# A change to a kernel

A Trainium2 kernel in raw Bass. Each change is traced through the code before it is run; then its result is given, and at the end why.

## The inputs

From the reference program:

~~~python
kernel_name = 'mk_decoder_preln_d1_seqx_r8_393b5d'
~~~

The reference program's inputs, by name, type and shape:

~~~text
x: float32 [16, 128, 256]
ctx_512: float32 [16, 128, 64]
L0_attn_Wq: float32 [256, 2048]
L0_attn_Wk: float32 [256, 512]
L0_attn_Wv: float32 [256, 512]
L0_attn_Wo: float32 [2048, 256]
L0_attn_lam: float32 [16]
L0_xattn_Wq: float32 [2048, 256]
L0_xattn_w_kc_q: float32 [16, 128, 192]
L0_xattn_w_kc_kv: float32 [16, 128, 64]
L0_xattn_W_qr: float32 [16, 192, 64]
L0_xattn_W_kr: float32 [16, 64, 64]
L0_xattn_Wo: float32 [256, 2048]
L0_ffn_gate_w: float32 [16, 256]
L0_ffn_w1: float32 [16, 352, 256]
L0_ffn_w2: float32 [16, 256, 176]
L0_ffn_shared_w1: float32 [704, 256]
L0_ffn_shared_w2: float32 [256, 352]
~~~

## The kernel

This version passes the check below. Parts that the changes do not touch are left out, as marked.

~~~python
import concourse.bass as bass
from concourse import mybir
from contextlib import ExitStack
B, S, DM = 16, 128, 256
KT = DM // 128
CB = 4
NC = B // CB
CW = CB * S
H, HG = 16, 4
NG = H // HG
UN = B
WINDOW = 64
QH = S // 2
SW = HG * S * 3 // 4
# ... lines 15 to 17 left out
XQ, XC = 192, 64
XT = HG * XQ // 128
XP = HG // 2
E, EI, SI, TOPK = 16, 176, 352, 6
# ... lines 22 to 25 left out
RB_QR = RB_KCQ + HG * XQ
# ... lines 27 to 50 left out
def expert_rows(tile):
    at, end = 128 * tile, 128 * tile + 128
    while at < end:
        e = at // EI
        to = min(end, EI * (e + 1))
        yield e, at - 128 * tile, to - 128 * tile
        at = to
def spread_dmas(g):
    return sum(len(list(expert_rows(c_tile(g, t)))) for t in range(SH_N if g == 0 else 0, TG))
def wait(eng, sem, value):
    if isinstance(value, int) and value <= 0:
        return
    eng.wait_ge(sem, value)
def decoder_kernel(nc, x, ctx_in, in_wqk, in_wv, in_wo, in_lam, in_taba, in_rawb, in_tabb, in_kvtab,
# ... lines 65 to 68 left out
    def sem(name):
        return ctx.enter_context(nc.semaphore(name))
    def sb(stack, name, shape, dt=f32):
        return stack.enter_context(nc.sbuf_tensor(name, shape, dt))
    with ctx:
# ... lines 74 to 84 left out
        idb = sb(ctx, "idb", [128, 128], bf16)
        maskf = sb(ctx, "maskf", [128, 128])
        maskb = sb(ctx, "maskb", [128, SW], bf16)
# ... lines 88 to 105 left out
        taba = sb(am, "taba", [128, 6, S])
        ktmp = sb(am, "ktmp", [128, 2, CW])
# ... lines 108 to 112 left out
        qab = sb(am, "qab", [128, 2, 2, HG, CW])
        ea = sb(am, "ea", [128, 2, 2, HG * S])[:, :, :, 0:SW]
        kva = sb(am, "kva", [128, 2, 3, CW])
# ... lines 116 to 168 left out
        ps = ctx.enter_context(nc.psum_tensor("ps", [128, 8, 512], f32))
        def bank(n):
            return ps[:, n, :]
        def quads(ap):
            return ap.rearrange("p (h k) -> p h k", k=S)
# ... lines 174 to 178 left out
        ln_tp, ln_f = sem("ln_transposed"), sem("ln_feature_major")
        ln_h, ln_l, ln_l2 = sem("ln_high"), sem("ln_low_first_tile"), sem("ln_low_second_tile")
        a_raw, a_tab = sem("a_raw_loaded"), sem("a_tables_loaded")
        a_wvl, a_wld = sem("a_wv_loaded"), sem("a_weights_loaded")
# ... lines 183 to 189 stand in the diff
        a_df, a_re, a_dd = sem("a_difference"), sem("a_clipped"), sem("a_denominator")
        a_cb, a_dn = sem("a_norm_ready"), sem("a_weights_normed")
        a_tp, a_pt, a_pv = sem("a_transposed"), sem("a_pt_ready"), sem("a_pv")
        a_woh, a_wol, a_ol = sem("a_wo_high"), sem("a_wo_low"), sem("a_o_low")
# ... lines 194 to 209 left out
        c_z, c_g, c_u = sem("c_gate_constants"), sem("c_gate_done"), sem("c_up_done")
        c_cd, c_cw = sem("c_comb_stored"), [sem("c_comb_spread_even"), sem("c_comb_spread_odd")]
        c_sg, c_hs, c_h = sem("c_silu"), sem("c_silu_comb"), sem("c_hidden_ready")
        c_hr, c_l = sem("c_hidden_high"), sem("c_hidden_low")
# ... lines 214 to 222 stand in the diff
                   ("final", 12, 0): [("prep", 0)], ("final", 12, 1): [("prep", 1)],
                   ("final", 13, 0): [("prep", 2)], ("final", 13, 1): [("prep", 3)], ("final", 13, 2): [("prep", 4)],
                   ("final", 14, 0): [("prep", 5)], ("final", 14, 1): [("ln", 5, 0)], ("final", 14, 2): [("ln", 5, 1)],
# ... lines 226 to 240 left out
        def bcast(tab):
            return tab.unsqueeze(1).broadcast_to([128, CB, S])
# ... lines 243 to 256 left out
        def b_split(ap, h):
            first, at = b_rows(h)
            return [ap[:, first:first + 2, :, at:at + 64],
                    ap[:, 4 + first // 2, :, at:at + 64].rearrange("p k (j a) -> p j k a", j=2)]
# ... lines 261 to 265 left out
        def b_slot(u, s, final=False):
# ... lines 267 to 293 left out
        A_S, B_S = [ps[:, 0:2, :], ps[:, 2:4, :]], ps[:, 0:2, 0:XP * S].rearrange("q i (p k) -> q i p k", k=S)
        def early(ap):
            return ap[..., 0:XP * QH].rearrange("... (p k) -> ... p k", k=QH)
        def late(ap):
            return ap[..., XP * QH:SW].rearrange("... (p k) -> ... p k", k=S)
        def a_blocks(ap):
            return [early(ap)[..., p, :] for p in range(XP)] + [late(ap)[..., p, :] for p in range(XP)]
        def by_head(ap):
            return ap.rearrange("p h (b q) -> p b h q", b=2)
        def by_block(ap):
            return ap.rearrange("p (b h q) -> p b h q", b=2, q=QH)
        PTB, OB, YB, PJ, QRB = 4, 5, 6, 7, 7
        C_G, C_U, C_X = [2, 3], [4, 5], [6, 7]
        def ln_bank(c, kt):
            return 2 * (c % 2) + kt
        def ex_before(g, c, t):
            if c < 0:
                g, c = g - 1, c + NC
            if isinstance(g, int) and g <= 0:
# ... lines 313 to 320 left out
        def _(sp):
            for c in range(NC):
# ... lines 323 to 328 left out
                if c == 1:
                    sp.dma_start(taba[:, :, :], in_taba).then_inc(a_tab, 16)
                    for at in (0, QH):
                        sp.dma_start(maskf[at:at + QH, 0:QH], mask[0:QH, 0:QH]).then_inc(s_mask, 16)
                        sp.dma_start(masku[at:at + QH, :], mask[QH:S, :]).then_inc(s_mask, 16)
                    sp.dma_start(wv[:, :, :], in_wv).then_inc(a_wvl, 16)
            sp.dma_start(nlam[:, :], in_lam).then_inc(a_wld, 16)
            sp.dma_start(wo[:, :, :], in_wo).then_inc(a_wld, 16)
            for g in range(NG):
                if g < NG - 1:
# ... lines 339 to 348 stand in the diff
            sp.wait_ge(a_vf, NG * NC)
            sp.wait_ge(a_pf, NG * NC * AW)
            sp.wait_ge(a_k, NG * NC)
            sp.dma_start(kvin[:, :, :], ctx_in.rearrange("b p d -> p b d")).then_inc(b_ctx, 16)
            sp.dma_start(kvtab[:, :, :], in_kvtab).then_inc(b_ctx, 16)
            for at in (0, 64):
                sp.dma_start(tabb[at:at + 64, 0, :, :], in_tabb[0:64, 0]).then_inc(b_ctx, 16)
                sp.dma_start(tabb[at:at + 32, 1, :, :], in_tabb[96:128, 0]).then_inc(b_ctx, 16)
                sp.dma_start(tabb[at + 32:at + 64, 1, :, :], in_tabb[0:32, 1]).then_inc(b_ctx, 16)
                sp.dma_start(tabb[at:at + 32, 2, :, :], in_tabb[64:96, 0]).then_inc(b_ctx, 16)
                sp.dma_start(tabb[at + 32:at + 64, 2, :, :], in_tabb[32:64, 1]).then_inc(b_ctx, 16)
            sp.wait_ge(s_cst2, 2)
            sp.dma_start(gw[:, :, 0:E], in_gate).then_inc(c_gws, 16)
            def cross(taken):
                sp.wait_ge(b_if, taken + 1)
                for at in range(0, 128, 32):
                    to = at + 32 if at % 64 == 0 else at - 32
                    sp.dma_start(qsw[to:to + 32, :, :], qcs[at:at + 32, 0:2, 1, :]).then_inc(b_sw, 16)
# ... lines 367 to 383 left out
            def store_comb(r):
                sp.wait_ge(c_cc, 1)
                for j in range(CB):
                    at = CW * r + S * j
                    sp.dma_start(comb_d[:, at:at + S], combt[E * j:E * (j + 1), r, :]).then_inc(c_cd, 16)
            def spread(g, c):
# ... lines 390 to 393 left out
                wait(sp, c_hs, 0 if (g, c) == (0, 0) else ex_before(g, c - 1, 0))
# ... lines 395 to 414 left out
        def _(pe):
# ... lines 416 to 448 left out
            def a_project(g_to, c, item, fresh, turns=1):
                if turns > 1:
                    wait(pe, a_pf, item + 1 - turns)
                elif item == AV + 1:
                    pe.wait_ge(a_vf, (g_to * NC + c) + 1)
                elif item == 0 and AV == AN - 1:
                    pe.wait_ge(a_vf, g_to * NC + c)
                else:
                    wait(pe, a_pf, (g_to * NC + c) * AW + a_tile(item))
                to = PJ - (item % turns if turns > 1 else 0)
                if item == AV:
                    for j in range(CB):
                        tok = slice(S * (CB * c + j), S * (CB * c + j + 1))
                        for kt in range(KT):
                            last = pe.matmul(quads(bank(to))[:, j, :], xnf[:, kt, tok],
                                             wv[:, kt, bass.ds(g_to * 128, 128)], start=kt == 0, stop=kt == KT - 1)
                else:
                    if fresh:
                        pe.wait_ge(a_lo, g_to * AW + (a_tile(item) + 1))
                    t = slice(128 * a_tile(item), 128 * a_tile(item) + 128)
                    last = three_pass(bank(to), lambda kt: wah[:, kt, t], lambda kt: wal[:, kt, t], c)
                last.then_inc(a_pj, 1)
            def a_unit(g, u, first=False, final=False, drain=False):
                n, c, j = g * UN + u, u // CB, u % CB
                def slot(s):
                    if not drain and (j, s) in A_SLOT and not (final and c == NC - 1):
# ... lines 475 to 477 left out
                        if first and not ahead and A_SLOT[j, s] == 0:
                            ln_ready(c + 1)
                        a_project(g + 1 if ahead else g, (c + 1) % NC, A_SLOT[j, s], ahead)
                    for what in A_EXTRA.get((a_part(first, final, drain), u, s), []):
# ... lines 482 to 489 left out
                        else:
                            ahead = [i for k, i in A_SLOT.items() if k <= (j, s)]
                            if final and c == NC - 1:
                                ahead = []
                            pe.wait_ge(a_pf, (g * NC + (c + 1)) * AW + len([i for i in ahead if i != AV]))
# ... lines 495 to 504 left out
                    for kt in range(KT):
                        ln_turn(2, kt, OB + kt)
                if not drain:
# ... lines 508 to 527 stand in the diff
                    pe.wait_ge(a_dn, n - 1)
                    wait(pe, a_pt, n - 2)
                    if first and u == 2:
                        pe.wait_ge(ln_h, 2 * 2 + KT)
                    if first and u == 2:
                        pe.wait_ge(a_ptz, 1)
                    for p in range(XP):
                        pe.transpose(quads(bank(PTB))[0:QH, p, :], early(ea[:, u % 2, 0, :])[:, p, :], idf[:, :])
                    for p in range(XP):
                        last = pe.transpose(quads(bank(PTB))[:, XP + p, :], late(ea[:, u % 2, 0, :])[:, p, :], idf[:, :])
                    last.then_inc(a_tp, 1)
                slot(1)
                if two:
                    w = (u - 2) % UN
                    pe.wait_ge(a_pt, n - 1)
                    wait(pe, a_ol, n - 2)
                    pe.matmul(bank(OB), quads(kva[:, (w // CB) % 2, 2, :])[:, w % CB, :],
                              pt[:, u % 2, :, :], start=True, stop=True).then_inc(a_pv, 1)
                if not (first and u < 3):
# ... lines 547 to 549 left out
                    wait(pe, a_y, n - 3)
                    for h in range(HG):
                        for i, (o_, w_) in enumerate(((oah, woh), (oah, wol), (oal, woh))):
                            last = pe.matmul(ps[:, YB, 0:DM], o_[:, (u - 3) % 2, h, :], w_[:, h, :],
                                             start=h == 0 and i == 0, stop=h == HG - 1 and i == 2)
                    last.then_inc(a_wo, 1)
                slot(2)
            def b_prep(g_to, t, bk):
                pe.wait_ge(b_raw_s, g_to * 16 + 16)
                if t < HG:
# ... lines 560 to 564 left out
                for k in range(XT // 2):
                    for h, a, w, row in b_segments(XT // 2 * (t - HG) + k):
                        p, i = h // 2, h % 2
                        at = RB_QR + 2 * p * 2 * XQ + XQ * i + a
                        last = pe.matmul(bk[row:row + w, 128 * k:128 * (k + 1)], raw_b[:, at:at + w],
                                         raw_b[:, RB_KR + 128 * p:RB_KR + 128 * (p + 1)], start=True, stop=True)
                return last
            def b_contract(g_to, c, n, steps):
                q = g_to * NC + c
                pe.wait_ge(b_rp, XT // 2 * q + (1 if steps[0] == 0 else 3))
                if steps[0] == 0:
                    wait(pe, b_if, n - 1)
                    wait(pe, b_qs, q)
# ... lines 578 to 587 left out
            def b_do(g_to, c, what, n):
                kind, t = what
                bk = bank(2 + n_par(n))
                wait(pe, b_if, n - 1)
                if kind == "prep":
                    b_prep(g_to, t, bk).then_inc(b_it, 1)
                    return
                if kind == "qr":
                    b_contract(g_to, c, n, (1, 2)).then_inc(b_it, 1)
                    return
                if kind == "qb":
                    if c == 0:
                        pe.wait_ge(b_if, prep_of(g_to, t) + 1)
# ... lines 601 to 616 left out
            def b_unit(g, u, first=False, final=False, drain=False):
                n, c, j = g * UN + u, u // CB, u % CB
                def slot(s):
# ... lines 620 to 638 left out
                    for what in b_slot(u, s, final):
                        ahead = c == NC - 1 or what[0] == "prep"
                        g_to = g + 1 if ahead and what[0] != "wco" else g
# ... lines 642 to 644 left out
                if not drain:
# ... lines 646 to 648 left out
                    wait(pe, b_ex, n)
                    for p in range(XP):
                        for i in range(2):
                            for q in range(2):
                                d, at = slice(64 * i, 64 * i + 64), S * j + 64 * q
# ... lines 654 to 657 left out
                if two:
                    pe.wait_ge(b_dn, n - 1)
                    wait(pe, b_pt, n - 2)
# ... lines 661 to 664 left out
                if not (first and u < 3):
# ... lines 666 to 668 left out
                    wait(pe, b_y, n - 3)
# ... lines 670 to 674 left out
                if two:
                    w = (u - 2) % UN
                    pe.wait_ge(b_pt, n - 1)
                    wait(pe, b_ol, n - 2)
# ... lines 679 to 687 left out
            def c_gate(g, k, c, t):
# ... lines 689 to 691 left out
                if isinstance(g, int) and g == 0 and t == 0:
                    ln_ready(2 * NC + c)
                wait(pe, c_sg, v - 1)
                three_pass(bank(C_G[k % 2]), lambda kt: wch[:, t, 128 * kt:128 * (kt + 1)],
                           lambda kt: wcl[:, t, 128 * kt:128 * (kt + 1)], c).then_inc(c_g, 1)
            def c_up(g, k, c, t):
                v = g * (NC * TG) + k
                wait(pe, c_h, v - 1)
                three_pass(bank(C_U[k % 2]), lambda kt: wch[:, t, 256 + 128 * kt:384 + 128 * kt],
                           lambda kt: wcl[:, t, 256 + 128 * kt:384 + 128 * kt], c).then_inc(c_u, 1)
            def c_logits():
                pe.wait_ge(c_gws, 16)
                pe.wait_ge(ln_h, 3 * NC * KT)
                for kt in range(KT):
                    for c in range(NC):
                        last = pe.matmul(ps[EQ * c:EQ * (c + 1), C_X[0], :], gw[:, kt, :], xnf[:, kt, CW * c:CW * (c + 1)],
                                         start=kt == 0, stop=kt == KT - 1, skip_group_check=True)
                last.then_inc(c_lg, 1)
            def c_token_major():
                pe.wait_ge(c_lt, 1)
                for j in range(CB):
                    last = pe.transpose(quads(bank(C_X[1]))[:, j, :], glt[:, S * j:S * (j + 1)], idf[:, :])
# ... lines 714 to 721 left out
            for c in range(len(A_START)):
# ... lines 723 to 725 left out
                    ln_ready(0)
                for item in A_START[c]:
                    if item == AV:
# ... lines 729 to 734 stand in the diff
                a_unit(0, u, first=True)
            for g in range(1, NG - 1):
                for u in range(UN):
# ... lines 738 to 760 left out
            def c_down(v, par, g, c, t):
                pe.wait_ge(c_l, v + 1)
                begin, end = c_ends(g, c, t)
                if begin:
                    wait(pe, c_y, c_runs(g, c, t))
                for j in range(CB):
                    for i, (h_, w_) in enumerate(((hhh, wch), (hhh, wcl), (hhl, wch))):
                        last = pe.matmul(ps[:, j // 2, DM * (j % 2):DM * (j % 2 + 1)],
                                         h_[:, par, S * j:S * (j + 1)], w_[:, t, 2 * KT * 128:RC_T],
                                         start=begin and j % 2 == 0 and i == 0, stop=end and i == 2,
                                         skip_group_check=True)
                last.then_inc(c_dn, 1)
            def c_unit(g, k, c, t, before):
                v = g * (NC * TG) + k
                first = isinstance(g, int) and g == 0
# ... lines 776 to 805 left out
        def _(dve):
            def ln_stats(m):
# ... lines 808 to 821 left out
                dve.tensor_scalar(veps[:, CB * c:CB * (c + 1)], mv[:, CB * c:CB * (c + 1), 1], LN_EPS, None,
                                  ALU.add).then_inc(ln_var, 1)
            def ln_norm(m):
                c = m % NC
                dve.wait_ge(ln_rs, m + 1)
                wait(dve, ln_tp, 2 * (m - 2) + 2)
                for j in range(CB):
                    b = CB * c + j
                    last = dve.tensor_scalar(xnt[:, c % 2, j, :], x_sb[:, b, :], mv[:, b, 0:1], rstd[:, b:b + 1],
                                             ALU.subtract, ALU.mult)
                last.then_inc(ln_xt, 1)
            def ln_low(m):
                tok = slice(CW * (m % NC), CW * (m % NC + 1))
# ... lines 835 to 846 left out
            def a_take(g_to, c, item, turns=1):
                chunk = g_to * NC + c
                if item == AV:
                    return
# ... lines 851 to 857 stand in the diff
                                                 taba[at:at + 64, 3, :].unsqueeze(1).broadcast_to([64, CB, S]),
                                                 ALU.mult)
# ... lines 860 to 868 stand in the diff
                if i == 0:
                    dve.wait_ge(b_ctx, 16 * 12)
                    for d in (0, half):
                        dve.tensor_tensor(kvt[:, :, d:d + half], kvin[:, :, half - d:XC - d],
                                          kvtab[:, 1, d:d + half].unsqueeze(1).broadcast_to([128, B, half]),
                                          ALU.mult).then_inc(b_kv, 1)
                elif i == 1:
                    dve.wait_ge(a_pv, NG * UN - CB)
                    dve.tensor_tensor(kvr[:, :, 0, :], kvin[:, :, :],
                                      kvtab[:, 0, :].unsqueeze(1).broadcast_to([128, B, XC]), ALU.mult).then_inc(b_kv, 1)
                else:
                    dve.wait_ge(b_kv, 3)
                    dve.tensor_tensor(kvr[:, :, 0, :], kvr[:, :, 0, :], kvt[:, :, :], ALU.add).then_inc(b_kv, 1)
# ... lines 882 to 886 left out
            def a_ratio(n, par):
                dve.wait_ge(a_r2, n + 1)
                dve.tensor_tensor(ratio[:, par, :], rec2[:, par, :], sums[:, par, 0:4], ALU.mult).then_inc(a_rt, 1)
            def a_rho(n, par, g):
                dve.wait_ge(a_rt, n + 1)
                dve.tensor_tensor(rho[:, par, :], ratio[:, par, :], nlams[:, bass.ds(g * HG, HG)], ALU.mult)\
                   .then_inc(a_rh, 1)
            def a_diff(n, par):
                dve.wait_ge(a_rh, n + 1)
                for h, (e0, e1) in enumerate(zip(a_blocks(ea[:, par, 0, :]), a_blocks(ea[:, par, 1, :]))):
                    last = dve.scalar_tensor_tensor(out=e0, in0=e1, scalar=rho[:, par, h:h + 1], in1=e0,
                                                    op0=ALU.mult, op1=ALU.add)
                last.then_inc(a_df, 1)
            def a_den(n, par):
                dve.wait_ge(a_re, n + 1)
                dve.scalar_tensor_tensor(out=den[:, par, :], in0=sums[:, par, 0:4], scalar=DIFF_EPS,
                                         in1=rsum[:, par, :], op0=ALU.mult, op1=ALU.add).then_inc(a_dd, 1)
# ... lines 904 to 906 left out
            def add_x(b, done, n, added):
                dve.wait_ge(done, n + 1)
                dve.tensor_tensor(x_sb[:, b, :], ps[:, YB, 0:DM], x_sb[:, b, :], ALU.add).then_inc(added, 1)
            def a_unit(g, u, first=False, final=False, drain=False):
# ... lines 911 to 913 left out
                def slot(s):
                    if not drain and (j, s) in A_SLOT and not (final and c == NC - 1):
# ... lines 916 to 932 left out
                if not (first and u < 3) and not (drain and u >= 3):
                    dve.wait_ge(a_o, n - 2)
                    wait(dve, a_wo, n - 4)
# ... lines 936 to 939 left out
                if not drain:
                    dve.wait_ge(a_sc, n + 1)
                    wait(dve, a_ex, n - 1)
# ... lines 943 to 1004 left out
            def b_unit(g, u, first=False, final=False, drain=False):
                n = g * UN + u
                def slot(s):
                    if drain:
                        return
                    for what in b_slot(u, s, final):
                        to = ("qr", (u // CB + 1) % 2) if what[0] == "qr" else what
# ... lines 1012 to 1014 left out
                if not (first and u < 3) and not (drain and u >= 3):
                    dve.wait_ge(b_o, n - 2)
                    wait(dve, b_wo, n - 4)
# ... lines 1018 to 1020 left out
                if not drain:
                    dve.wait_ge(b_sc, n + 1)
                    wait(dve, b_ex, n - 1)
                    dve.tensor_reduce(negmax[:, u % 2, 0:HG].rearrange("q (i p) -> q i p", i=2), B_S, axis=AX.X,
                                      op=ALU.max, negate=True).then_inc(b_mx, 1)
                if not (first and u < 1) and not (drain and u >= 1):
                    par = (u - 1) % 2
                    dve.wait_ge(b_ex, n)
                    wait(dve, b_dn, n - 2)
                    dve.reciprocal(rsum[:, par, :], sums[:, par, 0:HG]).then_inc(b_rs, 1)
# ... lines 1031 to 1065 left out
            def gate_take():
                dve.wait_ge(c_lm, 1)
                src = ps[:, C_X[1], :].rearrange("p (j c e) -> p c j e", j=CB, c=NC)[:, :, :, 0:E]
                step(dve.tensor_copy(gl[:, :, :].rearrange("p (c j) e -> p c j e", j=CB), src))
            def gate(i):
                flat = "p b e -> p (b e)"
                def over_e(ap):
                    return ap.unsqueeze(2).broadcast_to([128, B, E])
                thr = g8[:, :, TOPK - 1:TOPK].broadcast_to([128, B, E])
                if i == 0:
                    step(dve.tensor_reduce(gmx[:, :], gl[:, :, :], axis=AX.X, op=ALU.max, negate=True))
                    step(dve.tensor_tensor(gl[:, :, :], gl[:, :, :], over_e(gmx[:, :]), ALU.add))
                elif i == 1:
                    dve.wait_ge(c_ge, 1)
                    step(dve.tensor_reduce(gsum[:, :], ge[:, :, :], axis=AX.X, op=ALU.add))
                    step(dve.reciprocal(grec[:, :], gsum[:, :]))
                    step(dve.tensor_tensor(gp[:, :, :], ge[:, :, :], over_e(grec[:, :]), ALU.mult))
# ... lines 1083 to 1085 left out
                else:
                    step(dve.tensor_tensor(ggt[:, :, :], gp[:, :, :], thr, ALU.is_gt))
                    step(dve.tensor_tensor(geq[:, :, :], gp[:, :, :], thr, ALU.is_equal))
                    step(dve.tensor_reduce(gn[:, :], ggt[:, :, :], axis=AX.X, op=ALU.add))
                    step(dve.tensor_scalar(glim[:, :], gn[:, :], -1.0, float(TOPK), ALU.mult, ALU.add))
                    step(dve.tensor_tensor_scan(gcum[:, :, :].rearrange(flat), gone[:, :, :].rearrange(flat),
                                                geq[:, :, :].rearrange(flat), 0.0, ALU.mult, ALU.add))
                    step(dve.tensor_tensor(gcum[:, :, :], gcum[:, :, :], over_e(glim[:, :]), ALU.is_le))
                    step(dve.tensor_tensor(gcum[:, :, :], gcum[:, :, :], geq[:, :, :], ALU.mult))
                    step(dve.tensor_tensor(gcum[:, :, :], gcum[:, :, :], ggt[:, :, :], ALU.add))
                    step(dve.tensor_tensor(gp[:, :, :], gp[:, :, :], gcum[:, :, :], ALU.mult))
# ... lines 1097 to 1101 left out
            dve.wait_ge(a_tab, 16)
            ln_norm(1)
            dve.wait_ge(s_const, 16)
            dve.wait_ge(s_mask, 64)
            dve.tensor_copy(idb[:, :], idf[:, :]).then_inc(s_cst, 1)
# ... lines 1107 to 1113 stand in the diff
                a_take(0, 0, item, turns=A_TURNS)
            ln_low(1)
            for item in A_START[1]:
                a_take(0, 0, item, turns=A_TURNS)
            dve.wait_ge(a_pf, AW)
            dve.memset(quads(bank(PTB))[QH:S, 0:XP, :], 0.0).then_inc(a_ptz, 1)
            ln_stats(2)
            dve.wait_ge(a_wld, 32)
            for i in range(2):
                rows = slice(QH * i, QH * i + QH)
                of_head = nlam[rows, :].rearrange("r (g p i) -> r g p i", p=XP, i=2)[:, :, :, i]
                dve.tensor_scalar(nlams[rows, :].rearrange("r (g b p) -> r g b p", b=2, p=XP),
                                  of_head.unsqueeze(2).broadcast_to([QH, NG, 2, XP]), -1.0, None, ALU.mult)\
# ... lines 1127 to 1153 left out
            def c_add(v, c, added):
                dve.wait_ge(c_dn, v + 1)
                for i in range(2):
                    dst = x_sb[:, CB * c + 2 * i:CB * c + 2 * i + 2, :].rearrange("p b d -> p (b d)")
                    last = dve.tensor_tensor(dst, bank(i), dst, ALU.add)
                last.then_inc(c_y, 1)
            def c_unit(g, k, c, t):
# ... lines 1161 to 1166 left out
                dve.tensor_tensor(hh[:, par, :], bank(C_U[par]), sg[:, par, :], ALU.mult).then_inc(c_h, 1)
# ... lines 1168 to 1187 left out
        def _(act):
            def copy(dst, src):
                return act.activation(dst, src, ACT.Copy)
            def ln_take(m, kt, bk):
                tok = slice(CW * (m % NC), CW * (m % NC + 1))
# ... lines 1193 to 1199 left out
            def a_high(g_to, tile):
                act.wait_ge(a_raw, g_to * 16 + 16)
                copy(a_split_tile(wah, tile), a_raw_tile(tile)).then_inc(a_hi, 1)
            def a_take_v(g_to, c, turns=1):
                act.wait_ge(a_pj, (g_to * NC + c) * AN + (AV + 1))
                copy(quads(kva[:, c % 2, 2, :]), quads(bank(PJ - AV % turns))).then_inc(a_vf, 1)
            def exps(n, u, maps, mx, ex, free, dst):
                par = u % 2
                act.wait_ge(mx, n + 1)
                wait(act, free, n - 1)
                for m in range(maps):
                    for h in range(HG):
                        i = m * HG + h
                        src = a_blocks(A_S[par][:, m, :])[h] if maps == 2 else B_S[:, h // XP, h % XP, :]
                        last = act.activation(dst(m, h), src, ACT.Exp, bias=negmax[:, par, i:i + 1],
                                              accum_out=sums[:, par, i:i + 1])
                last.then_inc(ex, 1)
            def a_unit(g, u, first=False, final=False, drain=False):
                n, c, j = g * UN + u, u // CB, u % CB
                def slot(s):
                    item = A_SLOT.get((j, s))
# ... lines 1221 to 1227 left out
                    for what in A_EXTRA.get((a_part(first, final, drain), u, s), []):
                        if what[0] == "ln":
                            ln_take(what[1], what[2], PJ)
                        elif what[0] == "prep":
                            b_take(0, 0, what, what[1], None, bank(PJ))
                        elif what[0] == "kt2":
# ... lines 1234 to 1240 stand in the diff
                        act.wait_ge(a_wld, 32)
                    wait(act, a_wo, n - 3)
                    copy(woh[:, :, :], wo[:, bass.ds(g * HG, HG), :]).then_inc(a_woh, 1)
                slot(0)
                two = not (first and u < 2) and not (drain and u >= 2)
                if two:
                    act.wait_ge(a_tp, n - 1)
                    wait(act, a_pv, n - 3)
                    copy(pt[:, u % 2, :, :], quads(bank(PTB))).then_inc(a_pt, 1)
                if not (first and u < 1) and not (drain and u >= 1):
                    act.wait_ge(a_df, n)
                    par = (u - 1) % 2
                    wait(act, a_dd, n - 2)
# ... lines 1254 to 1259 left out
                if two:
                    act.wait_ge(a_pv, n - 1)
                    wait(act, a_wo, n - 3)
                    copy(by_head(oah[:, (u - 2) % 2, :, :]), by_block(bank(OB))).then_inc(a_o, 1)
                if not drain and not (final and u >= UN - 2):
                    act.wait_ge(a_ex, n + 1)
                    copy(A_S[u % 2][:, :, 0:SW], maskb[:, :].unsqueeze(1).broadcast_to([128, 2, SW])).then_inc(a_mk, 1)
# ... lines 1267 to 1270 left out
            def b_take(g_to, c, what, n, par, bk=None):
# ... lines 1272 to 1275 left out
                elif kind == "prep" and t < HG:
# ... lines 1277 to 1279 left out
                    for high, src in zip(b_split(wbh, t), b_columns(bk)):
                        last = copy(high, src)
# ... lines 1282 to 1285 left out
            def b_unit(g, u, first=False, final=False, drain=False):
# ... lines 1287 to 1301 left out
                if two:
                    act.wait_ge(b_tp, n - 1)
                    wait(act, b_pv, n - 3)
                    copy(pt[:, u % 2, :, :], quads(bank(PTB))).then_inc(b_pt, 1)
# ... lines 1306 to 1308 left out
                if two:
                    act.wait_ge(b_pv, n - 1)
                    wait(act, b_wo, n - 3)
# ... lines 1312 to 1315 left out
            def c_high(g_to, t):
                act.wait_ge(c_raw_s, g_to * 16 + 32)
# ... lines 1318 to 1354 left out
            def c_unit(g, k, c, t, final=False):
# ... lines 1356 to 1358 left out
                wait(act, c_h, v - 1)
                act.activation(sg[:, par, :], bank(C_G[par]), ACT.Silu).then_inc(c_sg, 1)
                act.wait_ge(c_h, v + 1)
                wait(act, c_dn, v - 1)
# ... lines 1363 to 1390 left out
        def _(pool):
            def ln_rstd(m):
                cs = slice(CB * (m % NC), CB * (m % NC + 1))
                pool.wait_ge(ln_var, m + 1)
                pool.tensor_tensor(rstd[:, cs], veps[:, cs], mhalf[:, cs], ALU.pow).then_inc(ln_rs, 1)
            def ln_low(m):
                tok = slice(CW * (m % NC), CW * (m % NC + 1))
# ... lines 1398 to 1404 left out
                    ln_low(m)
            def a_low(g_to, tile):
                pool.wait_ge(a_hi, g_to * AW + (tile + 1))
                pool.tensor_tensor(a_split_tile(wal, tile), a_raw_tile(tile), a_split_tile(wah, tile).bitcast(f32),
# ... lines 1409 to 1415 stand in the diff
                    last = pool.tensor_tensor(part, part, rden[:, par, XP * i:XP * (i + 1)].unsqueeze(2)
                                              .broadcast_to([128, XP, (QH, S)[i]]), ALU.mult)
                last.then_inc(a_dn, 1)
            def norm(n, par, ready, done, src, rec):
                pool.wait_ge(ready, n + 1)
                pool.tensor_tensor(src[:, par, :, :], src[:, par, :, :],
                                   rec[:, par, :].unsqueeze(2).broadcast_to([128, HG, S]), ALU.mult).then_inc(done, 1)
            def a_unit(g, u, first=False, final=False, drain=False):
# ... lines 1424 to 1435 left out
                    ln_rstd(5)
                if final and u == 15:
                    ln_low(5)
                if drain and u == 0:
# ... lines 1440 to 1451 stand in the diff
                        if item != AV:
                            a_low(g + 1, a_tile(item))
            def c_low(g_to, t):
                pool.wait_ge(c_hi, g_to * TG + (t + 1))
# ... lines 1456 to 1462 left out
            a_low(0, 1)
            ln_rstd(1)
            ln_low(0)
            for tile in range(2, AW):
# ... lines 1467 to 1472 stand in the diff
                a_unit(0, u, first=True)
            with pool.Fori(1, NG - 1) as g:
                for u in range(UN):
                    a_unit(g, u)
            for u in range(UN):
                a_unit(NG - 1, u, final=True)
            def rope(g_to, c, j, item):
                pool.wait_ge(b_if, item + 1)
                f, s = b_at(2 * j), b_at(2 * j + 1)
                pool.tensor_tensor(qcs[:, f, 0, :], qcs[:, f, 0, :], qcs[:, s, 1, :], ALU.add)
                pool.tensor_tensor(qcs[:, s, 0, :], qcs[:, s, 0, :], qcs[:, f, 1, :], ALU.add).then_inc(b_rp, 1)
            def tails(g_to, c):
                pool.wait_ge(b_sw, 64 * (g_to * NC + (c + 1)))
                pool.tensor_tensor(qcs[:, 0:2, 0, :], qcs[:, 0:2, 0, :], qsw[:, :, :], ALU.add).then_inc(b_rp, 1)
# ... lines 1487 to 1536 left out
            def c_scale(g, c, t):
# ... lines 1538 to 1542 left out
                pool.tensor_tensor(sg[:, par, :], sg[:, par, :], cw[:, c % 2, t, :], ALU.mult).then_inc(c_hs, 1)
# ... lines 1544 to 1557 left out
def _tables(np):
    f = np.float32
    pos = np.arange(S, dtype=f)
    def table(dim, rep):
        inv = (f(1.0) / np.power(f(10000.0), np.arange(0, dim, 2, dtype=f) / f(dim))).astype(f)
        ang = (pos[:, None] * inv[None, :]).astype(f).astype(np.float64)
        cos, sin = np.cos(ang), np.sin(ang)
        if rep:
            return np.repeat(cos, 2, axis=1), np.repeat(sin, 2, axis=1)
# ... lines 1567 to 1573 stand in the diff
    b_tab = np.stack([np.tile(cq, (2, 1)).reshape(3, 128, S), np.tile(sq, (2, 1)).reshape(3, 128, S)])
    b_tab = b_tab.transpose(2, 1, 0, 3)
    ck, sk = table(XC, True)
    sk = np.concatenate([-sk[:, :XC // 2], sk[:, XC // 2:]], axis=1)
    kv = np.stack([ck, sk], axis=1)
    q, k = np.arange(S)[:, None], np.arange(S)[None, :]
    mask = np.where((k <= q) & (k >= q - WINDOW + 1), 0.0, NEG)
    sel = np.zeros((CG + 1, 128, TG, 128))
    for g in range(CG + 1):
        for t in range(TG):
            for i in range(128):
                e = ((g % CG) * TG + t) * 128 + i
                rows = [e // EI + E * m for m in range(3)] if e < E * EI else [3 * E]
                sel[g, rows, t, i] = 1.0
    to = lambda a: np.ascontiguousarray(a.astype(f))
    return to(a_tab), to(b_tab), to(kv), to(mask), to(np.eye(128)), sel.astype(f)
def kernel(**inputs):
    import numpy as np
    import concourse.bacc as _bacc
    from concourse.bass_utils import run_bass_kernel_spmd as _run
    w = {k: np.asarray(v) for k, v in inputs.items()}
    a_tab, b_tab, kvtab, mask, ident, sel = _tables(np)
    f = np.float32
    def rows(a):
        return a.reshape(KT, 128, -1).transpose(1, 0, 2)
    def again(a):
        return np.concatenate([a, a[:1]], axis=0)
    wq, wk, wv = w["L0_attn_Wq"], w["L0_attn_Wk"], w["L0_attn_Wv"]
    a_wqk = []
    for g in range(NG):
        k = wk[:, 128 * g:128 * (g + 1)]
        a_wqk.append(rows(np.concatenate([k[:, :64], k[:, :64], k[:, 64:], k[:, 64:],
                                          wq[:, 512 * g:512 * (g + 1)]], axis=1)))
    a_wv = rows(wv)
    a_wo = w["L0_attn_Wo"].reshape(H, 128, DM).transpose(1, 0, 2)
    a_lam = np.broadcast_to(w["L0_attn_lam"][None, :], (128, H))
# ... lines 1610 to 1613 left out
    b_raw = np.zeros((NG, 128, RB_N), f)
    for g in range(NG):
        for i in range(HG):
# ... lines 1617 to 1653 left out
~~~

## The check

Each version is built for the chip and then run in the instruction-level simulator with its race detector on. The run must end, and the outputs must be finite and agree with the reference within bounds. A version can fail by a data race, a semaphore race, a deadlock, NaN or inf, wrong values, a read of memory that it has not written, or a refusal by the build. The simulator fills memory that was never written with NaN and refuses most reads of bytes that still belong to an earlier tile. The race detector takes semaphore waits and drains, with what follows from them, as order. Queue order serves between TensorE's matmuls and transposes, except in the row-tile case below; on another engine it does not order a compute instruction's write after an earlier compute instruction's read, whatever the distance. It also counts as data races, when nothing orders them, two engines on one PSUM bank and 32-partition quadrant, reads included; two matmuls from different row tiles of one tiling mode into one bank and quadrant; and two Pool instructions in which different Q7 cores both read or both write the same 16 partitions, the cores being counted from each operand's start partition. A wait on an engine's compute instruction covers its earlier compute instructions. Most reads of SBUF or PSUM bytes last written under another tensor's name are refused, padding included.

## Change 1, to the kernel above

~~~diff
--- before.py
+++ after.py
@@ -183,7 +183,7 @@
         a_hi, a_lo = sem("a_w_high"), sem("a_w_low")
         a_vf = sem("a_values_taken")
         a_pj, a_pf, a_k = sem("a_projected"), sem("a_projection_taken"), sem("a_k_ready")
-        a_kd, a_tn = sem("a_k_copied"), sem("a_table_negated")
+        a_qx, a_qr, a_tn = sem("a_q_sines_crossed"), sem("a_q_rotated"), sem("a_table_negated")
         a_sc, a_mx, a_ex = sem("a_scores"), sem("a_negmax"), sem("a_exp")
         a_mk = sem("a_mask_in_place")
         a_r2, a_rt, a_rh = sem("a_rec2"), sem("a_ratio"), sem("a_rho")
@@ -214,9 +214,9 @@
         c_dn, c_y = sem("c_down_done"), sem("c_x_added")
         s_out, s_cst2, c_gws = sem("out_stored"), sem("mhalf_ready"), sem("c_gate_weights_loaded")
         block = ctx.enter_context(nc.Block())
-        A_ITEMS = ["k", "q0", "q1", "q2", "v", "q3"]
+        A_ITEMS = ["k", "q0", "q1", "q2", "q3", "v"]
         AN, AV = len(A_ITEMS), A_ITEMS.index("v")
-        A_SLOT = {(0, 1): 0, (1, 0): 1, (1, 1): 2, (2, 1): 3, (3, 0): 4, (3, 1): 5}
+        A_SLOT = {(0, 0): 0, (0, 1): 1, (1, 0): 2, (1, 1): 3, (2, 0): 4, (3, 0): 5}
         AW = AN - 1
         A_EXTRA = {("first", 3, 0): [("ln", 3, 0)], ("first", 7, 0): [("ln", 3, 1)],
                    ("final", 11, 0): [("ln", 4, 0)], ("final", 11, 1): [("ln", 4, 1)],
@@ -339,10 +339,11 @@
                     sp.wait_ge(a_lo, g * AW + AW)
                     sp.dma_start(raw_a[:, :, :], in_wqk[g + 1]).then_inc(a_raw, 16)
                 for c in range(NC):
-                    sp.wait_ge(a_k, g * NC + c + 1)
-                    for m in range(2):
-                        for at in (0, 64):
-                            sp.dma_start(kva[at:at + 64, c % 2, m, :], ktmp[64 * m:64 * m + 64, 0, :]).then_inc(a_kd, 16)
+                    for h in range(HG if g or c else 0):
+                        sp.wait_ge(a_pf, (g * NC + c) * AW + (h + 2))
+                        for to, at in ((64, 0), (0, 64)):
+                            sp.dma_start(qab[to:to + 64, 1 - c % 2, 1, h, :], qab[at:at + 64, c % 2, 1, h, :])\
+                              .then_inc(a_qx, 16)
             sp.wait_ge(a_woh, NG)
             sp.wait_ge(a_wol, NG)
             sp.dma_start(raw_b[:, :], in_rawb[0]).then_inc(b_raw_s, 16)
@@ -508,20 +509,21 @@
                     if j == 0:
                         pe.wait_ge(a_pf, (g * NC + (c + 1)) * AW)
                         pe.wait_ge(a_vf, g * NC + (c + 1))
-                        pe.wait_ge(a_kd, 64 * (g * NC + (c + 1)))
+                        pe.wait_ge(a_k, g * NC + (c + 1))
+                        pe.wait_ge(a_qr, HG * (g * NC + (c + 1)))
                     wait(pe, a_mk, n - 1)
                     tok = slice(S * j, S * (j + 1))
-                    for m in range(2):
-                        sc = A_S[u % 2][:, m, 0:SW]
-                        if first and u < 2:
-                            pe.matmul(sc, idb[:, :], maskb[:, :], start=True, stop=False, skip_group_check=True)
-                        for at, to, keys in ((QH, late(sc), S), (0, early(sc), QH)):
-                            for h in range(HG):
-                                rows = slice(QH * (h % 2), QH * (h % 2) + QH)
-                                last = pe.matmul(to[rows, h // 2, :],
-                                                 qab[:, c % 2, m, h, S * j + at:S * j + at + QH],
-                                                 kva[:, c % 2, m, S * j:S * j + keys],
-                                                 start=False, stop=at == 0, skip_group_check=True)
+                    if first and u < 2:
+                        for m in range(2):
+                            pe.matmul(A_S[u % 2][:, m, 0:SW], idb[:, :], maskb[:, :], start=True, stop=False,
+                                      skip_group_check=True)
+                    for at, part, keys in ((QH, late, S), (0, early, QH)):
+                        for m, h in ((0, 0), (1, 1), (0, 1), (1, 0), (0, 2), (1, 3), (0, 3), (1, 2)):
+                            rows, d = slice(QH * (h % 2), QH * (h % 2) + QH), slice(64 * m, 64 * m + 64)
+                            last = pe.matmul(part(A_S[u % 2][:, m, 0:SW])[rows, h // 2, :],
+                                             qab[d, c % 2, 0, h, S * j + at:S * j + at + QH],
+                                             kva[d, c % 2, 0, S * j:S * j + keys],
+                                             start=False, stop=at == 0, skip_group_check=True)
                     last.then_inc(a_sc, 1)
                 two = not (first and u < 2) and not (drain and u >= 2)
                 if two:
@@ -729,6 +731,7 @@
                         pe.wait_ge(a_wvl, 16)
                     a_project(0, 0, item, True, A_TURNS)
             pe.wait_ge(a_vf, 1)
+            pe.wait_ge(a_pf, AW)
             pe.wait_ge(s_cst, 3)
             pe.wait_ge(a_wld, 32)
             for u in range(UN):
@@ -851,7 +854,7 @@
                 dve.wait_ge(a_pj, chunk * AN + (item + 1))
                 src, par = quads(bank(PJ - (item % turns if turns > 1 else 0))), c % 2
                 if item == 0:
-                    wait(dve, a_kd, 64 * chunk)
+                    wait(dve, a_k, chunk)
                     dve.tensor_tensor(quads(ktmp[:, 0, :]), src, bcast(taba[:, 4, :]), ALU.mult)
                     for to_, at in ((64, 0), (0, 64)):
                         last = dve.tensor_tensor(quads(ktmp[to_:to_ + 64, 1, :]), src[at:at + 64],
@@ -860,9 +863,14 @@
                     last.then_inc(a_pf, 1)
                     return
                 h = a_tile(item) - 1
-                to = ((qab[:, par, 0, h, :], 0), (qab[:, par, 1, h, :], 1))
-                for dst, tab in to:
-                    last = dve.tensor_tensor(quads(dst), src, bcast(taba[:, tab, :]), ALU.mult)
+                dve.tensor_tensor(quads(qab[:, par, 0, h, :]), src, bcast(taba[:, 0, :]), ALU.mult)
+                if turns == 1:
+                    last = dve.tensor_tensor(quads(qab[:, par, 1, h, :]), src, bcast(taba[:, 1, :]), ALU.mult)
+                else:
+                    for to_, at in ((64, 0), (0, 64)):
+                        last = dve.tensor_tensor(quads(qab[to_:to_ + 64, 1 - par, 1, h, :]), src[at:at + 64],
+                                                 taba[at:at + 64, 1, :].unsqueeze(1).broadcast_to([64, CB, S]),
+                                                 ALU.mult)
                 last.then_inc(a_pf, 1)
             def kv_step(i):
                 half = XC // 2
@@ -1107,7 +1115,7 @@
             dve.tensor_copy(early(maskb[:, :]), maskf[:, 0:QH].unsqueeze(1).broadcast_to([128, XP, QH]))\
                .then_inc(s_cst, 1)
             dve.tensor_copy(late(maskb[:, :]), masku.unsqueeze(1).broadcast_to([128, XP, S])).then_inc(s_cst, 1)
-            dve.tensor_scalar(taba[64:128, 0, :], taba[64:128, 0, :], -1.0, None, ALU.mult).then_inc(a_tn, 1)
+            dve.tensor_scalar(taba[64:128, 1, :], taba[64:128, 1, :], -1.0, None, ALU.mult).then_inc(a_tn, 1)
             dve.tensor_scalar(taba[:, 3, :], taba[:, 3, :], -1.0, None, ALU.mult).then_inc(a_tn, 1)
             dve.wait_ge(a_tn, 2)
             for item in A_START[0]:
@@ -1234,7 +1242,7 @@
                             r = what[1]
                             act.wait_ge(b_kvp, r + 1)
                             if r == 0:
-                                act.wait_ge(a_sc, NG * UN - CB)
+                                act.wait_ge(a_sc, NG * UN - CB + 1)
                             copy(kt2[:, CB * r:CB * (r + 1), :], quads(bank(PJ))).then_inc(b_kvc, 1)
                 if u == 3 and not drain:
                     if first:
@@ -1409,7 +1417,16 @@
                                    ALU.subtract).then_inc(a_lo, 1)
             def a_keys(g_to, c):
                 pool.wait_ge(a_pf, (g_to * NC + c) * AW + 1)
-                pool.tensor_tensor(ktmp[:, 0, :], ktmp[:, 0, :], ktmp[:, 1, :], ALU.add).then_inc(a_k, 1)
+                pool.tensor_tensor(kva[:, c % 2, 0, :], ktmp[:, 0, :], ktmp[:, 1, :], ALU.add).then_inc(a_k, 1)
+            def a_queries(g_to, c, heads):
+                for h in heads:
+                    if isinstance(g_to, int) and g_to == 0 and c == 0:
+                        pool.wait_ge(a_pf, h + 2)
+                    else:
+                        pool.wait_ge(a_qx, 32 * (g_to * (NC * HG) + (HG * c + h + 1 - HG)))
+                    q = qab[:, c % 2, 0, h, :]
+                    pool.tensor_tensor(q, q, qab[:, 1 - c % 2, 1, h, :], ALU.add).then_inc(a_qr, 1)
+            A_TURNED = [(), (0,), (1, 2), (3,)]
             def a_norm(n, par):
                 pool.wait_ge(a_cb, n + 1)
                 for i, part in enumerate((early(ea[:, par, 0, :]), late(ea[:, par, 0, :]))):
@@ -1440,12 +1457,13 @@
                     ln_rstd(6)
                 if drain:
                     return
-                if final and c >= NC - 2:
-                    if u == UN - 2 * CB:
-                        a_keys(g, NC - 1)
+                if final and c == NC - 1:
                     return
                 if j == 0:
                     a_keys(g + 1 if c == NC - 1 else g, (c + 1) % NC)
+                a_queries(g + 1 if c == NC - 1 else g, (c + 1) % NC, A_TURNED[j])
+                if final:
+                    return
                 if 0 < u - CB * (NC - 2) <= CB:
                     for s in range(2):
                         item = A_SLOT.get(((u - 1) % CB, s), AV)
@@ -1467,6 +1485,7 @@
                 a_low(0, tile)
             a_keys(0, 0)
             ln_low(1)
+            a_queries(0, 0, range(HG))
             ln_rstd(2)
             ln_rstd(3)
             for u in range(UN):
@@ -1567,7 +1586,7 @@
         return cos, sin
     c, s = (t.T for t in table(128, False))
     cc = lambda a, b: np.concatenate([a, b], axis=0)
-    a_tab = np.stack([cc(c, s) / 8, cc(s, c) / 8, cc(c, -c), cc(-s, s), cc(c, c), cc(s, s)], axis=1)
+    a_tab = np.stack([cc(c, c) / 8, cc(s, s) / 8, cc(c, -c), cc(-s, s), cc(c, c), cc(s, s)], axis=1)
     cq, sq = (t.T for t in table(XQ, True))
     half = XQ // 2
     sq = np.concatenate([sq[half:], -sq[:half]], axis=0)
~~~

### Trace

1. The diff, hunk by hunk.
 - Semaphores: `a_kd` goes; `a_qx` and `a_qr` come.
 - `A_ITEMS` puts v last (AV = 5, AW = 5). `A_SLOT` becomes (0,0) k, (0,1) q0, (1,0) q1, (1,1) q2, (2,0) q3, (3,0) v.
 - SP: the four `kva` DMAs per chunk go. Two DMAs per head now cross the halves of `qab[.., c%2, 1, h]` into `qab[.., 1-c%2, 1, h]`, each adding 16 to `a_qx`.
 - PE: waits on `a_k` and `a_qr`. Scores use 64-row operands `qab[d, c%2, 0]` and `kva[d, c%2, 0]`, into bank m of `A_S`.
 - PE start: adds `wait_ge(a_pf, AW)`.
 - DVE: the k item waits on `a_k`. The q items write cosine and sine products, already crossed when turns > 1. The negation moves to table 1.
 - ACT: the `kt2` copy waits for one more `a_sc`.
 - Pool: `a_keys` writes `kva`. `a_queries` adds `qab[.., 1-c%2, 1, h]` into `qab[.., c%2, 0, h]`. The schedule is `A_TURNED`.
 - Host: tables 0 and 1 become cc(c,c)/8 and cc(s,s)/8.

2. Arithmetic. With halves x1 and x2, table 0 gives c·x1 and c·x2. Table 1, negated on rows 64..127, gives s·x1 above and -s·x2 below. Crossing puts -s·x2 on the upper half and s·x1 on the lower. The sums are c·x1 - s·x2 and c·x2 + s·x1, a rotation. K keeps the `ktmp` form, and its columns are ordered k[:64], k[:64], k[64:], k[64:]. Rows 0..63 of the tile therefore belong to the first half of K, duplicated in the host tile. Does `kva` then hold both maps' keys at d = 0..63 and 64..127?

3. The old code sent `ktmp[64m:64m+64]` to both halves of map m. Map m's rotated key was therefore exactly rows 64m..64m+63 of `ktmp[:, 0]`. The new `kva[d, c%2, 0]` with `d = slice(64*m, ...)` takes the same rows. For q, old map 0 was [c·x; -s·x] over 128 rows and map 1 was [s·x; c·x], each dotted with the key twice. Old map 0 gives the key's product with c·x1 - s·x2, and map 1 gives its product with s·x1 + c·x2. The new d rows hold those two vectors. The values agree.

4. PE row tiles. Order (0,0), (1,1), (0,1), (1,0)...: m = 0 is the 64-row tile at 0 writing bank m = 0 of the pair, and m = 1 is the tile at 64 writing bank 1. Do two row tiles meet in one bank? `A_S[u % 2][:, m, 0:SW]` ties the bank to m, and d is tied to m too, so each bank sees one row tile. The full-height mask matmul is queued before them and is not another row tile of the 64-row mode. Every score has `start=False`, so no bits are cleared beneath another head. Operands start at partition 0 or 64 on both sides. Closed.

5. `kva` lifetime. `a_keys` for chunk c+1 waits `a_pf` for k, which follows the k projection in slot (0,0) of chunk c. That projection is queued after the last scores of chunk c-1, the previous readers of that parity. Matmuls complete in program order by the Trainium skill's TensorE page, so its `a_pj` covers them. `ktmp` is rewritten only after `wait(dve, a_k, chunk)`. The readers wait `a_k >= g*NC+c+1`. Closed.

6. `qab` lifetime. q0 of chunk c+1 is in slot (0,1), after PE's `wait_ge(a_qr, HG*(g*NC+c+1))`. DVE's new sine products go to parity c+1 = 1-c%2, where the crossed sines of chunk c stood, and Pool has read those by then. For chunk (0,0), DVE writes the crossed form itself and Pool waits `a_pf >= h+2`. SP's loop skips that chunk. Closed, provided each `a_qr` truly follows its crossing DMAs.

7. The `a_qx` counts. SP, g = 0, c = 1:
 - h = 0 waits `a_pf >= 7` and issues two DMAs (total 32).
 - h = 1 waits `a_pf >= 8` (total 64).
 - h = 2 waits `a_pf >= 9` (total 96).
 - h = 3 waits `a_pf >= 10` (total 128).
 Pool waits 32*(4+h+1-4) = 32, 64, 96, 128. For g = 1, c = 0, h = 0 it waits 32*(16+0+1-4) = 416 = 32*13, the thirteenth crossed head after 12 in group 0. The totals match. Can later increments fill an earlier wait, though?

8. Take head 0 of chunk 1. Pool waits 32 in unit 1. SP issues head 0's pair and then waits only on `a_pf >= 8`, which is DVE's take of q1. DVE does that once `a_pj` for q1 arrives, and q1 is projected in slot (1,0). `a_project` waits `a_pf` of the previous item and, for new weights, `a_lo`; neither follows from `a_qx` or `a_qr`. PE waits on `a_qr` only at j == 0, and there for the chunk already finished. SP has no wait on `a_qx` or `a_qr` at all. So head 1's pair can be in flight while head 0's is unfinished, and 32 is reachable from one DMA of head 0 plus one of head 1.

9. Could another chain close it? Heads 1 and 2 are the plainer case. q1 is (1,0) and q2 is (1,1), both taken in unit 1, and Pool turns both in unit 2 through `A_TURNED[2] = (1, 2)`. Its wait for head 1 is 64. Head 2's DMAs are released by `a_pf >= 9`, which belongs to unit 1. In later groups unit 1's score waits (`a_mk`) and PE's wait on `a_dn >= n-1` depend on Pool's normalising of earlier units; in unit 1 of group 0 neither is emitted. None of them needs Pool's head-1 turn, which comes in the Pool unit after. Head 2's increments are thus not ordered after the wait at 64.

10. Does the shared SP queue order the completions? The Trainium skill's DMA page says completion is not FIFO per issuing engine. It also says that two DMAs in flight on one semaphore let a wait pass before the first has fully landed. The printed code elsewhere waits for a whole batch: `b_ctx` for 16*12, `s_mask` for 64. The combine spread holds separate even and odd semaphores. The removed `a_kd` was safe because all four DMAs of a chunk were counted in one wait. The next chunk's set followed a k take that had waited `a_kd`. The new per-head waits lose that property.

11. Remaining places.
 - Deadlock: SP blocks at `a_lo >= g*AW+AW` before chunk 0 of g. The last low tile for g comes in Pool unit 11 of g-1, before Pool's first need of those crossings in unit 13. No cycle.
 - In `final`, Pool returns at c == NC-1 and `a_queries` serves chunks up to 3, so `a_qr` reaches HG*NC*NG.
 - `a_project` item 0 now waits `a_vf >= chunk`, which guards bank PJ after v.
 - The Pool adds span all 128 partitions from start 0, so no two cores share partitions.
 - The body of `a_tile` and `A_START` are left out.

12. Weighing. Values, row tiles, key lifetimes and progress hold on the printed lines. The fault is `pool.wait_ge(a_qx, 32 * (...))`: different DMAs' increments can meet it, first at chunk 1 of group 0. The same fault would let Pool read uncrossed sines, but what is met first is the ambiguous wait. The forecast is a semaphore race.

Verdict before the run: it fails with a semaphore race (chance of passing: 10 in 100).

### Result

The version failed with a semaphore race.

~~~text
SemaphoreRace: SP (I-72) increments semaphore 128:a_q_sines_crossed from 32 to 48 and is not ordered after Pool (I-13949)'s wait for it >= 32, which can be met by SP (I-69) (incremented it to 16), SP (I-70) (incremented it to 32) and also by SP (I-70) (incremented it to 32) and this update: on hardware the wait may pass after either.
~~~

## Trying a fix

Step 8 found it: Pool's wait for 32 on `a_q_sines_crossed` counts head 0's pair (SP I-69, I-70), while head 1's increment from 32 to 48 (SP I-72) is not ordered after it. Pool must count all HG heads of a chunk in one total.

~~~diff
--- before.py
+++ after.py
@@ -1424,8 +1424,8 @@
                         pool.wait_ge(a_pf, h + 2)
                     else:
-                        pool.wait_ge(a_qx, 32 * (g_to * (NC * HG) + (HG * c + h + 1 - HG)))
+                        pool.wait_ge(a_qx, 32 * (g_to * (NC * HG) + HG * c))
                     q = qab[:, c % 2, 0, h, :]
                     pool.tensor_tensor(q, q, qab[:, 1 - c % 2, 1, h, :], ALU.add).then_inc(a_qr, 1)
-            A_TURNED = [(), (0,), (1, 2), (3,)]
+            A_TURNED = [(), (), (), range(HG)]
             def a_norm(n, par):
                 pool.wait_ge(a_cb, n + 1)
~~~

Each wait now takes every crossing issued so far: 128 for chunk 1, 512 for chunk 0 of group 1. The next chunk's crossings follow its q takes, which follow PE's wait on `a_qr`, so none can fill the old total. All heads turn at j == 3, where head 3 was already awaited, so no deadlock is expected. The remaining risk is a second fault behind left-out lines. Chance of passing: 77 in 100.

The patched version passed the check.

The pass confirms that one total per chunk closes the semaphore race in the simulator; the patched version was not run on a chip. The patch cures the fault but orders more than needed: heads 0 to 2 now wait for head 3's crossing, and the staggered `A_TURNED` schedule is given up. "Pool must count all HG heads" is too strong, since a semaphore per head would also keep the counts apart.

## Why change 1 failed

For DMA increments such as these, a wait for a count is safe from a later increment only if that increment is ordered after the wait, or after the increments that the wait counted. The message applies this rule, and the Trainium skill's DMA page supports it: completion is not FIFO per issuing engine. Before the change, the whole-chunk total of `a_kd` protected the key copies; the crossings of the query sines are new. A chip could add half-crossed sines; this was not run.

The trace in hindsight. The forecast was right. Step 8 decided it, with the counts of step 7 and the DMA rule of step 10. The case of heads 1 and 2 in step 9 holds by the same code, but the message does not name it. The key layout in steps 2 and 3 leans partly on lines left out, such as how `a_raw_tile` picks columns. The patched version keeps the new tables, row tiles and key buffer, so its pass settles those doubts for the simulator. The deadlock question of step 11 is settled there only for the new schedule, with all heads turned at j == 3. No second fault was named.

To carry over. When a change replaces one wait for a whole batch of DMAs with a wait per item on one shared semaphore, check that the next item's increments are ordered after that wait or after the increments that it counts; otherwise give each item that can be in flight its own semaphore, or wait for the whole batch before using any of it.
